# A change to a kernel

A Trainium2 kernel in raw Bass. Each change is traced through the code before it is run; then its result is given, and at the end why.

## The inputs

From the reference program:

~~~python
kernel_name = 'mk_lm_tower_d1_tok_ids256_r4_b8b5ad'
~~~

The reference program's inputs, by name, type and shape:

~~~text
x: int32 [8, 2048]
L0_tok_freq_bands: float32 [32]
L0_tok_w1: float32 [64, 128]
L0_tok_b1: float32 [128]
L0_tok_gamma: float32 [128]
L0_tok_beta: float32 [128]
L0_tok_w2: float32 [128, 64]
L0_tok_b2: float32 [64]
L0_attn_slow_W: float32 [1296, 64]
L0_attn_out_W: float32 [64, 256]
L0_attn_ln_g: float32 [64]
L0_attn_ln_b: float32 [64]
L0_ffn_gate_w: float32 [64, 16]
L0_ffn_gate_b: float32 [16]
L0_ffn_w1: float32 [16, 64, 128]
L0_ffn_b1: float32 [16, 128]
L0_ffn_w2: float32 [16, 128, 64]
L0_ffn_b2: float32 [16, 64]
L0_ffn_gamma: float32 [64]
L0_ffn_beta: float32 [64]
~~~

## The kernel

This version passes the check below. Parts that the changes do not touch are left out, as marked.

~~~python
from contextlib import ExitStack
from itertools import chain, islice
import concourse.bass as bass
from concourse import mybir
P = 128
ROWS, T = 8, 2048
NT = T // P
D = 64
BINS = 32
HID = 128
H, DH = 8, 32
HH = H // 2
H_EXPS = 2 * (ROWS - 1)
HD = H * DH
E, F = 16, 128
# ... lines 16 to 21 left out
RSQRT = 2 + 3 * NEWTON
NORM = 7 + RSQRT
BIG = 3.0e38
TC = T // P
GROUPS = 2
GROWS = ROWS // GROUPS
# ... lines 28 to 30 left out
CHUNK = 2
CHUNKS = E // CHUNK
GB_SLOTS = 2
F32 = mybir.dt.float32
I32 = mybir.dt.int32
ALU = mybir.AluOpType
# ... lines 37 to 62 stand in the diff
        NT: ring_order(True, False, False)}
STEPS = dict(setup=20 + RSQRT + ROWS + 8, encode=9 + RSQRT, front=NORM + 6 + RSQRT, mix=6, dots=2, elu=5, rkprep=2, rksum=4, rdots=15,
             back=NORM + 2, gates=19, init=2, delta=14, rdelta=13, rec0=74, rec1=74, tail=NORM + 5)
def is_first(t):
    return isinstance(t, int) and t == 0
def fill(t, what, i=0):
    start = len(RING[-1]) + len(RING[0])
    if isinstance(t, int):
        start = {-1: 0, 0: len(RING[-1]), NT: start + len(FULL) * (NT - 2) + len(RING[NT - 1])}.get(
            t, start + len(FULL) * (t - 1))
        return start + RING.get(t, FULL).index((what, i))
    return t * len(FULL) + (start - len(FULL) + FULL.index((what, i)))
def parity(t, what, i=0):
    return fill(t if isinstance(t, int) else 2, what, i) % 2
class Stage:
    def __init__(self, eng, sem, name, tile):
        self.eng, self.sem, self.name, self.n = eng, sem, name, 0
        self.base = tile * STEPS[name]
    def did(self, ins):
        ins.then_inc(self.sem, 1)
        self.n += 1
    def settle(self):
        self.eng.wait_ge(self.sem, self.base + self.n)
    def then(self, ins):
        self.did(ins)
        self.settle()
# ... lines 89 to 102 stand in the diff
    return 4 + 10 * i
def REC_Z(i):
    return 1 if i == 0 else REC_P2(i - 1) + 1
def REC_EXP(i):
    return REC_P2(i) + 3
def wait(eng, sem, value):
    if not (isinstance(value, int) and value <= 0):
        eng.wait_ge(sem, value)
def build(nc, x, freq, tw1, tb1, tgam, tbet, tw2, tb2, slow, outw, lng, lnb, gw, gate_bias, fw1, fb1, fw2, fb2,
          fgam, fbet, dft_d, phase_d, ident_d, rank_d, out):
    ctx = ExitStack()
    with ctx:
        def sb(name, shape, dt=F32):
            return ctx.enter_context(nc.sbuf_tensor(name, shape, dt))
        def sem(name):
            return ctx.enter_context(nc.semaphore(name))
        def bank(name):
            return ctx.enter_context(nc.psum_tensor(name, [P, 512], F32))
        vec_ps = bank("vec_ps")
        l1_pair = ctx.enter_context(nc.psum_tensor("l1_pair", [P, GROUPS, 512], F32))
        l1_ps = [l1_pair[:, a, :] for a in range(GROUPS)]
        h_ps = [bank(f"h_ps{i}") for i in range(2)]
        ring_ps = [bank(f"ring_ps{i}") for i in range(2)]
        y_ps = bank("y_ps")
# ... lines 127 to 131 left out
        KQC, VC, RVC, RKC = 0, 2 * HD, 3 * HD + 2 * H, 4 * HD + 2 * H
# ... lines 133 to 137 left out
        w2 = sb("w2", [F, E, D])
        b2rows = sb("b2rows", [P, ROWS, D])
        gamb = sb("gamb", [P, 2, D])
        kqT = sb("kqT", [P, 2, GRAMS, 1 + SLOTS, GROUP])
        exT = sb("exT", [P, 2, GRAMS, ROWS, GROUP])
        last_kq = sb("last_kq", [P, 2, P])
        head_sum = sb("head_sum", [P, HL])
        raw = sb("raw", [P, ROWS, H, SLOTS])
# ... lines 146 to 151 left out
        rv = sb("rv", [P, H, ROWS, DH])
# ... lines 153 to 176 left out
        oT = sb("oT", [P, ROWS // 2, P])
        st = sb("st", [P, 8, ROWS])
        xf = sb("xf", [P, ROWS, D])
        xT = sb("xT", [P, 512])
        lg = sb("lg", [P, 6, ROWS, E])
# ... lines 182 to 194 stand in the diff
        phase = prod[0:FEATS].rearrange("p h s d -> p (h s d)")[:, 0:T + 2 * P]
        phase_now = hs[0:FEATS].rearrange("p s h d -> p (s h d)")[:, 0:2 * P]
        flat_v = v[:].rearrange("p h s d -> p (h s d)")
        flat_rv = rv[:].rearrange("p h s d -> p (h s d)")
        flat_ru = ru[:].rearrange("p h s d -> p (h s d)")
        flat_kq = kqT[:].rearrange("p c g s n -> p (c g s n)")
# ... lines 201 to 245 left out
        v_did = {name: sem("v_" + name) for name in STEPS if name != "setup"}
        ring_full = sem("ring_full")
        ring_taken = sem("ring_taken")
# ... lines 249 to 254 left out
        gb_loaded = [sem(f"gb_loaded{i}") for i in range(GB_SLOTS)]
        gx_ready = sem("gx_ready")
        l1_done = sem("l1_done")
        hT_ready = sem("hT_ready")
        l2_done = sem("l2_done")
        y_copied = sem("y_copied")
        z_summed = [sem(f"z_summed{i}") for i in range(2)]
        h_summed = [sem(f"h_summed{i}") for i in range(2)]
        hs_copied = [sem(f"hs_copied{i}") for i in range(2)]
# ... lines 264 to 270 stand in the diff
        def row(a):
            return a.rearrange("(a n) -> a n", a=1)
        def col(a):
# ... lines 274 to 276 left out
        def done(eng, stage, tiles):
            for name in ("rec0", "rec1") if stage == "rec" else (stage,):
                wait(eng, v_did[name], tiles * STEPS[name])
        @block.sync
        def _(sp):
            n = [0]
            def load(dst, src):
                sp.dma_start(dst, src).then_inc(loaded, 16)
# ... lines 285 to 311 left out
            load(w2[:], fw2.rearrange("e f h -> f e h"))
# ... lines 313 to 315 left out
            sp.wait_ge(b2_cleared, 1)
            for r in range(ROWS):
                q, a = r // GROUPS, r % GROUPS
# ... lines 319 to 343 stand in the diff
                        sp.wait_ge(gx_ready, t * E + CHUNK * (c - GB_SLOTS + 1))
                    for a in range(GROUPS):
                        sp.dma_start(gb[slot][a * D:(a + 1) * D],
                                     of_t[a:a + 1, c * CHUNK:(c + 1) * CHUNK, :].broadcast_to([D, CHUNK, 512])
                                     ).then_inc(gb_loaded[slot], 16)
            def store(t):
                sp.wait_ge(v_did["tail"], t * STEPS["tail"] + STEPS["tail"])
                sp.dma_start(out[:, bass.ds(t * P, P), :].rearrange("b p d -> p b d"), of_tile(t)).then_inc(out_stored, 16)
            move_grams(0)
            for t in range(NT + 1):
                if t > 0:
# ... lines 355 to 362 stand in the diff
            pool.memset(b2rows[:], 0.0).then_inc(b2_cleared, 1)
            def gate_inputs(t):
                pool.wait_ge(ring_taken, fill(t + 1, "xfT", 1) + 1)
                for e in range(E):
                    c, slot = e // CHUNK, e // CHUNK % GB_SLOTS
                    if e % CHUNK == 0:
                        per_tile = 16 * GROUPS * CHUNKS // GB_SLOTS
                        pool.wait_ge(gb_loaded[slot], t * per_tile + 16 * GROUPS * (c // GB_SLOTS + 1))
                    if e >= 2 or not is_first(t):
                        pool.wait_ge(l1_done, t * E + (e - 1))
                    pool.tensor_tensor(gx[e % 2][:], xT[:], gb[slot][:, e % CHUNK, :], ALU.mult).then_inc(gx_ready, 1)
# ... lines 374 to 379 left out
        def _(dve):
# ... lines 381 to 385 left out
            def run(steps):
                for _ in steps:
                    pass
            def weave(main, side, n):
                for _ in main:
                    for _ in range(n):
                        next(side, None)
# ... lines 393 to 467 left out
            for half in range(GROUPS):
                rows = slice(half * D, (half + 1) * D)
# ... lines 470 to 497 left out
            def front(t):
# ... lines 499 to 511 left out
                if not is_first(t):
                    dve.wait_ge(ring_full, fill(t - 2, "oT") + 1)
# ... lines 514 to 516 left out
            def elu(t):
                a = stage("elu", t)
                for p in range(4):
                    kind, c = p // 2, p % 2
                    dve.wait_ge(ring_taken, fill(t - 1, "kq", 2 * p + 1) + 1)
                    some = kqT[:, c, :, 1 + kind * ROWS:1 + (kind + 1) * ROWS, :]
# ... lines 523 to 529 stand in the diff
            def mix(t):
# ... lines 531 to 538 stand in the diff
                a.did(V.reciprocal(mk[:, :, ROWS:], raw[:, 0, :, ROWS:]))
                yield
                a.settle()
# ... lines 542 to 549 left out
            def dot(t):
                a = stage("dots", t)
                m = ROWS - 1
                a.did(V.tensor_tensor(dots[:, :, 0:m, :].rearrange("p h i s -> p i h s"), raw[:, 1:],
                                      mk[:].unsqueeze(1).broadcast_to([P, m, H, SLOTS]), ALU.mult))
                yield
                a.did(V.tensor_tensor(dots[:, :, m, SLOTS - 1], raw_last[:], mk[:, :, SLOTS - 1], ALU.mult))
                yield
                a.close()
            def init(t):
                a = stage("init", t)
                dve.wait_ge(ring_taken, fill(t - 1, "rv", ROWS // 2 - 1) + 1)
# ... lines 562 to 566 left out
            def rk_prep(t):
                a = stage("rkprep", t)
                dve.wait_ge(ring_taken, fill(t, "rk", ROWS // 2 - 1) + 1)
# ... lines 570 to 575 left out
            def rk_sum(t):
                a = stage("rksum", t)
                dve.wait_ge(rk_exp, t + 1)
                a.did(V.tensor_reduce(rkm[:], rk[:, :, 1:, :], AX, ALU.add))
                yield
                a.settle()
                a.did(V.reciprocal(rks[:], rkm[:]))
                yield
                a.settle()
                a.did(V.tensor_tensor(rub[:], rks[:], br[:, :, 1, :].rearrange("p s h -> p h s"), ALU.mult))
                yield
                a.settle()
                a.did(V.scalar_tensor_tensor(out=nrb[:], in0=rub[:], scalar=-1.0, in1=rks[:], op0=ALU.mult, op1=ALU.mult))
                yield
                a.close()
            def r_dot(t):
                a = stage("rdots", t)
                if not is_first(t):
                    dve.wait_ge(ring_full, fill(t, "hsT", ROWS // 2 - 1) + 1)
                for i in range(ROWS - 1):
                    m = ROWS - 1 - i
                    a.did(V.tensor_tensor(rprod[:, :, 0:m, :], rk[:, :, i + 2:, :],
                                           rk[:, :, i + 1:i + 2, :].broadcast_to([P, H, m, DH]), ALU.mult))
                    yield
                    a.settle()
                    a.did(V.tensor_reduce(rdots[:, :, i, i + 1:], rprod[:, :, 0:m, :], AX, ALU.add))
                    yield
                    a.settle()
                a.did(V.tensor_tensor(rdots[:], rdots[:], nrb[:].unsqueeze(2).broadcast_to([P, H, ROWS, ROWS]), ALU.mult))
                yield
                a.settle()
                a.close()
            def delta(t):
                a = stage("delta", t)
                for half in range(2):
                    wait(dve, h_summed[half], t * ROWS)
                for l in range(ROWS - 1, 0, -1):
                    m = ROWS - l
                    a.did(V.tensor_tensor(prod[:, :, 0:l, 0:m],
                                          dots[:, :, 0:l, l:l + 1].broadcast_to([P, H, l, m]),
                                          dots[:, :, l:l + 1, ROWS + l:].broadcast_to([P, H, l, m]), ALU.mult))
                    yield
                    a.settle()
                    a.did(V.tensor_tensor(dots[:, :, 0:l, ROWS + l:], dots[:, :, 0:l, ROWS + l:],
                                          prod[:, :, 0:l, 0:m], ALU.add))
                    yield
                    a.settle()
                a.close()
            def r_delta(t):
                a = stage("rdelta", t)
                a.did(V.memset(rdots[:].rearrange("p h i j -> p h (i j)")[:, :, 0::ROWS + 1], 1.0))
                for j in range(1, ROWS - 1):
                    m = ROWS - 1 - j
                    a.did(V.tensor_tensor(rprod[:, :, 0:j, 0:m],
                                          rdots[:, :, 0:j, j:j + 1].broadcast_to([P, H, j, m]),
                                          rdots[:, :, j:j + 1, j + 1:].broadcast_to([P, H, j, m]), ALU.mult))
                    yield
                    a.settle()
                    a.did(V.tensor_tensor(rdots[:, :, 0:j, j + 1:], rdots[:, :, 0:j, j + 1:], rprod[:, :, 0:j, 0:m],
                                          ALU.add))
                    yield
                    a.settle()
                a.close()
# ... lines 639 to 698 left out
            def back(t):
                a = stage("back", t)
                dve.wait_ge(vec_full, t * 3 + 1)
                a.did(V.tensor_tensor(hb[:], of_tile(t), vec_ps[:].rearrange("p (b d) -> p b d", b=ROWS), ALU.add))
                yield
                a.settle()
                yield from norm(a, hb[:])
                a.did(V.tensor_tensor(xf[:], cen[:], over_d(st[:, 3]), ALU.mult))
                a.close()
            def gates(t):
# ... lines 709 to 751 left out
                if not is_first(t):
                    dve.wait_ge(ring_full, fill(t, "gT") + 1)
# ... lines 754 to 757 left out
            def tail(t):
                a = stage("tail", t)
                dve.wait_ge(vec_full, t * 3 + 3)
                a.did(V.tensor_tensor(cen[:], vec_ps[:].rearrange("p (b d) -> p b d", b=ROWS), xf[:], ALU.add))
                yield
                a.settle()
                yield from norm(a, cen[:])
                a.did(V.tensor_tensor(sqr[:], cen[:], over_d(st[:, 3]), ALU.mult))
                yield
                a.settle()
                a.did(V.tensor_tensor(sqr[:], sqr[:], gamb[:, 0, :].unsqueeze(1).broadcast_to([P, ROWS, D]), ALU.mult))
                yield
                a.settle()
                a.did(V.tensor_tensor(sqr[:], sqr[:], gamb[:, 1, :].unsqueeze(1).broadcast_to([P, ROWS, D]), ALU.add))
                yield
                a.settle()
# ... lines 774 to 812 stand in the diff
            run(elu(0))
            iteration(0)
            iteration(1)
            with dve.Fori(2, NT - 2) as t:
# ... lines 817 to 822 stand in the diff
        @block.tensor
        def _(pe):
            T_ = nc.tensor
            pe.wait_ge(loaded, 16 * N_LOADS)
            pe.wait_ge(setup_steps, 7)
            for part in range(2):
                for c in range(TC):
                    mm = T_.matmul(vec_ps[0:3 * BINS, part * ROWS:(part + 1) * ROWS],
                                   dft[:, c, part * 3 * BINS:(part + 1) * 3 * BINS], sig[:, :, c],
                                   start=(c == 0), stop=(c == TC - 1))
            mm.then_inc(bins_summed, 1)
            for c in range(SLOW_CHUNKS):
                wait(pe, slow_copied, c - 1)
                T_.transpose(ring_ps[c % 2][:, 0:SLOW_CHUNK], slow_raw[:, c].rearrange("p a d -> p (a d)"),
                             ident[0:SLOW_CHUNK, 0:SLOW_CHUNK]).then_inc(slow_turned, 1)
            for c in range(4):
                some = (b1_row, b1_row2)[c // 2][:, 512 * (c % 2):512 * (c % 2) + 512]
                ps = (l1_ps[0], l1_ps[1], h_ps[0][:], h_ps[1][:])[c]
                T_.matmul(ps, mean_of, w1[0:D, 4 * c:4 * c + 4, :].rearrange("p e f -> p (e f)"), start=True, stop=False)
                T_.matmul(ps, minus_of, some, start=False, stop=True).then_inc(ffn_centred, 1)
            T_.matmul(y_ps[:, 0:E], mean_of, gate_w[0:D], start=True, stop=False)
            T_.matmul(y_ps[:, 0:E], minus_of, gate_b, start=False, stop=True).then_inc(ffn_centred, 1)
            pe.wait_ge(slow_copied, SLOW_CHUNKS)
            for c in range(2):
                mm = T_.transpose(ring_ps[0][:, c * D:(c + 1) * D], outw_raw[:, c * P:(c + 1) * P], ident[0:D, 0:D])
            mm.then_inc(outw_turned, 1)
# ... lines 849 to 853 left out
            def turn(s, k):
                wait(pe, hid_gelu, PARTS * s + (k - 1))
                for b in range(4):
                    mm = T_.transpose(h_ps[k % 2][:, b * P:(b + 1) * P], hn_enc[:, 512 * k + b * P:512 * k + (b + 1) * P],
                                      ident[:])
                mm.then_inc(hid_turned, 1)
            def tokens(s, k):
# ... lines 861 to 863 left out
                for b in range(4):
                    r = 4 * (k % 2) + b
                    mm = T_.matmul(token_ps[k // 2][:, r * D:(r + 1) * D],
                                   ge_enc[:, 512 * (k % 2) + b * P:512 * (k % 2) + (b + 1) * P], w2e, start=True, stop=True)
                mm.then_inc(token_summed, 1)
            def encode(s):
                pe.wait_ge(v_did["encode"], s * STEPS["encode"] + STEPS["encode"])
# ... lines 871 to 877 left out
            pe.wait_ge(setup_steps, STEPS["setup"])
# ... lines 879 to 883 left out
            def event(t, what, i, write):
                wait(pe, ring_taken, fill(t, what, i) - 1)
                write(ring_ps[parity(t, what, i)]).then_inc(ring_full, 1)
# ... lines 887 to 890 left out
            def o_turned(t):
                done(pe, "front", t + 1)
                def write(ps):
                    for c in range(ROWS // 2):
                        mm = T_.transpose(ps[:, c * P:(c + 1) * P],
                                          onorm[:, 2 * c:2 * c + 2, :].rearrange("p b d -> p (b d)"), ident[:])
                    return mm
# ... lines 898 to 906 stand in the diff
                else:
                    pair(t - 1, "rv", i, RVC)
            def keys(t, p):
                c0 = KQC + p * P
                for a in range(2):
                    wait(pe, ring_taken, fill(t - 1, "kq", 2 * p + a) - 1)
                for a in range(2):
                    rows = slice(a * D, (a + 1) * D)
                    T_.matmul(ring_ps[parity(t - 1, "kq", 2 * p + a)][:], slowT[rows, c0:c0 + P],
                              oT[rows].rearrange("p q n -> p (q n)"), start=True, stop=True).then_inc(ring_full, 1)
            def values(ps, t, r):
                mm = project(ps, 0, r, VC, HD + 2 * H)
                if r == ROWS - 1:
                    pe.wait_ge(v_did["elu"], t * STEPS["elu"] + STEPS["elu"])
                    for c in range(2):
# ... lines 922 to 942 stand in the diff
                    project(ps, 0, r, c0, HD)
                    return project(ps, HD, r + 2, c0, HD)
                event(t, what, i, write)
            def h_turned(t):
                for i in range(ROWS // 2):
                    for half in range(2):
                        pe.wait_ge(hs_copied[half], t * ROWS + (2 * i + 2))
                    def write(ps):
                        for k in range(4):
                            r, c = 2 * i + k // 2, k % 2
                            mm = T_.transpose(ps[:, k * P:(k + 1) * P],
# ... lines 954 to 956 left out
                pe.wait_ge(ring_taken, fill(t + 1, "hsT", ROWS // 2 - 1) + 1)
                if is_first(t):
                    pe.wait_ge(token_stored, NT)
                else:
                    pe.wait_ge(v_did["tail"], (t - 1) * STEPS["tail"] + 1)
                for r in range(ROWS):
                    for c in range(2):
# ... lines 964 to 970 stand in the diff
                        for k in range(2):
                            q = 2 * i + k
                            mm = T_.transpose(ps[:, k * P:(k + 1) * P],
# ... lines 974 to 979 stand in the diff
                                   start=True, stop=True)
                mm.then_inc(vec_full, 1)
                done(pe, "gates", t + 1)
                event(t + 1, "gT", 0, lambda ps: T_.transpose(ps[:, 0:P], g[:].rearrange("p e a q -> p (e a q)"), ident[:]))
            def recurrence(t, last):
                def summed(half, src, m, last):
                    for j in range(m):
                        mm = T_.matmul(h_ps[half][:, 0:HH * DH], ident[:], src[:, half * HH:(half + 1) * HH, j, :],
                                       start=(j == 0 and not last), stop=(j == m - 1 and last), skip_group_check=True)
                    return mm
                for i in range(ROWS):
                    for half in range(2):
                        pe.wait_ge(v_did[f"rec{half}"], t * STEPS[f"rec{half}"] + REC_Z(i))
                        wait(pe, hs_copied[half], t * ROWS + i)
                        summed(half, zprod, i + 1, False).then_inc(z_summed[half], 1)
                    for half in range(2):
                        pe.wait_ge(v_did[f"rec{half}"], t * STEPS[f"rec{half}"] + REC_P2(i))
                        summed(half, prod, i + 1, True).then_inc(h_summed[half], 1)
                    if not is_first(t):
                        experts(t - 1, *slots_beside(i))
# ... lines 1000 to 1016 stand in the diff
                        mm.then_inc(l1_done, 1)
                    e = slot - 1
                    if e < 0:
                        continue
                    pe.wait_ge(hT_ready, t * E + (e + 1))
                    if e == 0:
                        wait(pe, y_copied, t)
                        if is_first(t):
# ... lines 1025 to 1031 stand in the diff
                        for q in range(GROWS):
                            for a in range(GROUPS):
                                T_.matmul(y_ps[a * D:(a + 1) * D, q * P:(q + 1) * P], b2rows[:, GROUPS * q + a, :], gT[:],
                                          start=False, stop=False, skip_group_check=True)
            def y_turned(t):
                pe.wait_ge(y_copied, t + 1)
                pe.wait_ge(v_did["gates"], t * STEPS["gates"] + 1)
                for q in range(GROWS):
                    mm = T_.transpose(vec_ps[:, q * P:(q + 1) * P], ysb[:, q * P:(q + 1) * P], ident[:])
                mm.then_inc(vec_full, 1)
            def iteration(t):
                first, last = is_first(t), isinstance(t, int) and t == NT - 1
                if not first:
# ... lines 1045 to 1058 stand in the diff
            iteration(1)
            with pe.Fori(2, NT - 1) as t:
# ... lines 1061 to 1067 stand in the diff
        def _(act):
            S = nc.scalar
            act.wait_ge(loaded, 16 * N_LOADS)
            for c in range(SLOW_CHUNKS):
                act.wait_ge(slow_turned, c + 1)
                S.copy(slowT_raw[:, c * SLOW_CHUNK:(c + 1) * SLOW_CHUNK], ring_ps[c % 2][:, 0:SLOW_CHUNK]).then_inc(slow_copied, 1)
# ... lines 1074 to 1080 left out
            for dst, src in sorts:
                S.copy(dst, src).then_inc(slow_sorted, 1)
            act.wait_ge(outw_turned, 1)
            S.copy(outT[:].rearrange("p c d -> p (c d)"), ring_ps[0][:, 0:2 * D]).then_inc(slow_sorted, 1)
            assert len(sorts) + 1 == SORTS
            def copy_phases(s):
                S.copy(phase_now, phase[:, bass.ds(s * 2 * P, 2 * P)]).then_inc(phase_copied, 1)
            def squares(s):
                for k in range(PARTS):
                    act.wait_ge(hid_summed, PARTS * s + (k + 1))
                    S.activation(sq_enc[:, 512 * k:512 * k + 512], hid_ps[k], ACT.Square).then_inc(hid_squared, 1)
                copy_phases(s + 1)
            def encode(s):
                if not (isinstance(s, int) and s == PAIRS - 1):
                    squares(s + 1)
                for k in range(PARTS):
                    act.wait_ge(hid_turned, PARTS * s + (k + 1))
                    wait(act, token_summed, PARTS * s + (k - 1))
# ... lines 1099 to 1108 left out
            def take(t, what, i, copies):
                act.wait_ge(ring_full, fill(t, what, i) + 1)
                q = None
                for f in copies(ring_ps[parity(t, what, i)]):
                    q = f()
                q.then_inc(ring_taken, 1)
            def o_taken(t):
                take(t - 1, "oT", 0, lambda ps: [lambda: S.activation(
                    oT[:].rearrange("p c n -> p (c n)"), ps[:], ACT.Identity, bias=lngb[:, 1:2], scale=lngb[:, 0:1])])
            def ahead_taken(t, what, r):
                def v_copies(ps):
                    copies = [lambda: S.activation(be[:, r].rearrange("p a h -> p (a h)"), ps[:, HD:HD + 2 * H],
                                                   ACT.Exp, scale=-1.0),
                              lambda: S.copy(v[:, :, r, :], ps[:, 0:HD].rearrange("p (h d) -> p h d", h=H))]
                    if r == ROWS - 1:
                        copies.insert(0, lambda: S.copy(raw_last[:], ps[:, HD + 2 * H:HD + 3 * H]))
# ... lines 1125 to 1161 stand in the diff
                    dst[:, :, lo:lo + 3:2, :].rearrange("p h s d -> p s h d"),
                    ps[:].rearrange("p (s h d) -> p s h d", s=2, h=H))])
            def rk_taken(t):
# ... lines 1165 to 1167 left out
            def rk_exps(t):
                act.wait_ge(v_did["rkprep"], t * STEPS["rkprep"] + STEPS["rkprep"])
                S.activation(rk[:, :, 1:, :], rk[:, :, 1:, :], ACT.Exp).then_inc(rk_exp, 1)
# ... lines 1171 to 1174 left out
            def xf_taken(t):
                for i in range(2):
                    take(t + 1, "xfT", i, lambda ps: [lambda: S.add(
                        xT[:, 2 * i * P:2 * (i + 1) * P], ps[:, 0:2 * P], 1.0)])
            def gates_taken(t):
                act.wait_ge(v_did["gates"], t * STEPS["gates"] + GATE_EXP)
                S.activation(gt[:, 5], gt[:, 4], ACT.Exp).then_inc(gate_exp, 1)
                wait(act, g_stored, t * 16)
# ... lines 1183 to 1195 stand in the diff
            def iteration(t):
                last = isinstance(t, int) and t == NT - 1
                first = is_first(t)
# ... lines 1199 to 1213 stand in the diff
                    for half in range(2):
                        if i < ROWS - 1:
                            act.wait_ge(v_did[f"rec{half}"], t * STEPS[f"rec{half}"] + REC_EXP(i))
                            part = eh[:, half * HH:(half + 1) * HH]
                            S.activation(part, part, ACT.Exp).then_inc(h_exp, 1)
                        else:
                            act.wait_ge(h_summed[half], t * ROWS + ROWS)
                        S.copy(hs[:, i, half * HH:(half + 1) * HH],
                               h_ps[half][:, 0:HH * DH].rearrange("p (h d) -> p h d", h=HH)).then_inc(hs_copied[half], 1)
                    if not first:
                        experts(t - 1, *slots_beside(i))
# ... lines 1225 to 1234 stand in the diff
            iteration(1)
            with act.Fori(2, NT - 1) as t:
                iteration(t)
# ... lines 1238 to 1241 left out
            experts(NT - 1)
# ... lines 1243 to 1274 left out
~~~

## The check

Each version is built for the chip and then run in the instruction-level simulator with its race detector on. The run must end, and the outputs must be finite and agree with the reference within bounds. A version can fail by a data race, a semaphore race, a deadlock, NaN or inf, wrong values, a read of memory that it has not written, or a refusal by the build. The simulator fills memory that was never written with NaN and refuses most reads of bytes that still belong to an earlier tile. The race detector takes semaphore waits and drains, with what follows from them, as order. Queue order serves between TensorE's matmuls and transposes, except in the row-tile case below; on another engine it does not order a compute instruction's write after an earlier compute instruction's read, whatever the distance. It also counts as data races, when nothing orders them, two engines on one PSUM bank and 32-partition quadrant, reads included; two matmuls from different row tiles of one tiling mode into one bank and quadrant; and two Pool instructions in which different Q7 cores both read or both write the same 16 partitions, the cores being counted from each operand's start partition. A wait on an engine's compute instruction covers its earlier compute instructions. Most reads of SBUF or PSUM bytes last written under another tensor's name are refused, padding included.

## Change 1, to the kernel above

~~~diff
--- before.py
+++ after.py
@@ -37,26 +37,29 @@
 ACT = mybir.ActivationFunctionType
 AX = mybir.AxisListType.X
 BACK1 = [("hsT", i) for i in range(ROWS // 2)]
-BACK2 = [("xfT", 0), ("xfT", 1), ("gT", 0)]
-BESIDE = [[("kq", 0)],
-          [("kq", 1), ("v", 0)],
-          [("kq", 2), ("v", 1)],
-          [("kq", 3), ("v", 2)],
-          [("gram", 0), ("gram", 1), ("v", 3), ("rv", 0)],
-          [("gram", 2), ("gram", 3), ("gram", 4), ("v", 4), ("rv", 1)],
-          [("gram", 5), ("gram", 6), ("gram", 7), ("v", 5), ("rv", 2)],
-          [("v", 6), ("v", 7), ("rv", 3)]]
+KEYS1 = [("oT", 0)] + [("kq", i) for i in range(6)]
+XF = [("xfT", 0), ("xfT", 1)]
+KEYS2 = [("kq", 6), ("kq", 7)]
+GT = [("gT", 0)]
+BESIDE = [[("v", 0), ("v", 1), ("rv", 0)],
+          [("v", 2), ("v", 3), ("rv", 1)],
+          [("gram", 0), ("v", 4)],
+          [("gram", 1), ("v", 5)],
+          [("gram", 2), ("v", 6)],
+          [("gram", 3), ("v", 7)],
+          [("rv", 2), ("rv", 3)],
+          []]
 def fills_of(what, i):
-    return [(what, 2 * i), (what, 2 * i + 1)] if what in ("kq", "gram") else [(what, i)]
+    return [(what, 2 * i), (what, 2 * i + 1)] if what == "gram" else [(what, i)]
 AHEAD = [one for step in BESIDE for what, i in step for one in fills_of(what, i)]
-SLOTS_BESIDE = [1, 1, 1, 1, 0, 0, 0, 0]
+SLOTS_BESIDE = [1, 1, 2, 1, 2, 1, 1, 0]
 FFN_BEFORE = FFN_SLOTS - sum(SLOTS_BESIDE)
 def slots_beside(i):
     lo = FFN_BEFORE + sum(SLOTS_BESIDE[:i])
     return lo, lo + SLOTS_BESIDE[i]
 OWN = [("rk", i) for i in range(ROWS // 2)]
 def ring_order(back, own, ahead):
-    return BACK1 * back + OWN * own + BACK2 * back + [("oT", 0)] * ahead + AHEAD * ahead
+    return BACK1 * back + OWN * own + KEYS1 * ahead + XF * back + KEYS2 * ahead + GT * back + AHEAD * ahead
 FULL = ring_order(True, True, True)
 assert len(FULL) % 2 == 0
 RING = {-1: ring_order(False, False, True), 0: ring_order(False, True, True), NT - 1: ring_order(True, True, False),
@@ -89,14 +92,16 @@
     def close(self):
         self.settle()
         assert self.n == STEPS[self.name], (self.name, self.n)
-GROUP = 16
+GROUP = 8
 GRAMS = P // GROUP
+HALF_GRAMS = GRAMS // 2
+UNITS = 4
+PER_UNIT = HALF_GRAMS // UNITS
 HL = H // 2
 SLOTS = 2 * ROWS
-GRAM_DMA = 16 * GROUP
-ELU_AT = {15: 1, 24: 1, 33: 1, 36: 2}
-Y_ROW = 4
-TAIL_FROM = 48
+MOVES = 16 * GROUP * UNITS
+LOADS = 16 * ROWS
+ELU_AT = {1: 1, 4: 1, 7: 1, 10: 2}
 GATE_EXP = 13
 SORTS = 8
 def REC_P2(i):
@@ -182,13 +187,11 @@
         gt = sb("gt", [P, 8, ROWS])
         g = sb("g", [P, E, GROUPS, GROWS])
         gT = sb("gT", [P, P])
-        gb_all = sb("gb_all", [P, GB_SLOTS, CHUNK, 512])
-        gb = [gb_all[:, i] for i in range(GB_SLOTS)]
+        gb = [sb(f"gb{i}", [P, CHUNK, 512]) for i in range(GB_SLOTS)]
         gx = [sb(f"gx{i}", [P, 512]) for i in range(2)]
-        hT_all = sb("hT_all", [F, 2, GROUPS, 512])
-        hT = [hT_all[:, i] for i in range(2)]
-        gram = [gb_all[:].rearrange("p i e n -> p (i e n)").rearrange("p (n h s) -> p n h s", n=GROUP, h=H),
-                hT_all[:].rearrange("p i a n -> p (i a n)").rearrange("p (n h s) -> p n h s", n=GROUP, h=H)]
+        hT = [sb(f"hT{i}", [F, GROUPS, 512]) for i in range(2)]
+        gram = exT[:].rearrange("p e g s n -> p (e g s n)").rearrange("p (n j m) -> p n j m", n=GROUP, j=PER_UNIT)
+        gram_rows = nc.dram_tensor("gram_rows", (GRAMS, ROWS, HALF_GRAMS, H * SLOTS), F32, kind="Internal").ap()
         hb = sb("hb", [P, ROWS, D])
         ysb = gx[0]
         g_rows = nc.dram_tensor("g_rows", (E * ROWS, P), F32, kind="Internal").ap()
@@ -264,7 +267,8 @@
         ones_set = sem("ones_set")
         gram_full = sem("gram_full")
         gram_copied = sem("gram_copied")
-        gram_moved = [sem(f"gram_moved{i}") for i in range(2)]
+        gram_moved = sem("gram_moved")
+        raw_loaded = sem("raw_loaded")
         out_stored = sem("out_stored")
         block = ctx.enter_context(nc.Block())
         N_LOADS = 31
@@ -319,25 +323,24 @@
                 at = a * GROWS + q
                 sp.dma_start(b2rows[at:at + (E - 1) * ROWS + 1:ROWS, r, :], fb2).then_inc(b2_loaded, 16)
             def move_grams(t):
+                wait(sp, raw_loaded, t * LOADS)
+                for u in range(UNITS):
+                    sp.wait_ge(gram_copied, 2 * (t * UNITS + u) + 2)
+                    sp.wait_ge(ring_taken, fill(t - 1, "gram", 2 * u + 1) + 1)
+                    for n in range(GROUP):
+                        sp.dma_start(gram_rows[2 * n:2 * n + 2, :, PER_UNIT * u:PER_UNIT * (u + 1), :].rearrange(
+                            "a s j m -> (a s) (j m)"), gram[n::GROUP, n].rearrange("p j m -> p (j m)")
+                            ).then_inc(gram_moved, 16)
+                sp.wait_ge(gram_moved, t * MOVES + MOVES)
                 wait(sp, v_did["dots"], t * STEPS["dots"])
-                for gg in range(GRAMS):
-                    sp.wait_ge(gram_copied, 2 * (t * GRAMS + gg) + 2)
-                    sp.wait_ge(ring_taken, fill(t - 1, "gram", 2 * gg + 1) + 1)
-                    for n in range(GROUP):
-                        tok = gg * GROUP + n
-                        sp.dma_start(raw[tok:tok + 1].rearrange("p i h s -> p i (h s)"),
-                                     gram[gg % 2][n::GROUP, n].rearrange("p h s -> p (h s)")
-                                     ).then_inc(gram_moved[gg % 2], 16)
-            def grams_moved(tiles):
-                for half in range(2):
-                    wait(sp, gram_moved[half], tiles * GRAM_DMA * GRAMS // 2)
+                for i in range(ROWS):
+                    sp.dma_start(raw[:, i].rearrange("p h s -> p (h s)"), gram_rows[:, i]).then_inc(raw_loaded, 16)
             def gate_rows(t):
                 sp.wait_ge(ring_taken, fill(t + 1, "gT") + 1)
                 wait(sp, gx_ready, t * E)
                 sp.dma_start(g_rows, gT[:]).then_inc(g_stored, 16)
                 sp.wait_ge(g_stored, t * 16 + 16)
                 of_t = g_rows.rearrange("(e a q) p -> a e (q p)", e=E, a=GROUPS)
-                grams_moved(min(t + 2, NT))
                 for c in range(CHUNKS):
                     slot = c % GB_SLOTS
                     if c >= GB_SLOTS or not is_first(t):
@@ -355,8 +358,9 @@
                     gate_rows(t - 1)
                 if t < NT - 1:
                     move_grams(t + 1)
-                if t > 0:
-                    store(t - 1)
+                if t > 1:
+                    store(t - 2)
+            store(NT - 1)
             sp.wait_ge(out_stored, 16 * NT)
         @block.gpsimd
         def _(pool):
@@ -523,7 +527,7 @@
                     a.did(V.scalar_tensor_tensor(out=some, in0=exT[:, p % 2], scalar=1.0, in1=some, op0=ALU.min, op1=ALU.add))
                     yield
                 a.settle()
-                a.did(V.tensor_tensor(last_kq[:].rearrange("p c (g n) -> p c g n", g=GRAMS), kqT[:, :, :, ROWS, :],
+                a.did(V.tensor_tensor(last_kq[:].rearrange("p c (n g) -> p c g n", g=GRAMS), kqT[:, :, :, ROWS, :],
                                       kqT[:, :, :, SLOTS, :], ALU.mult))
                 yield
                 a.close()
@@ -531,8 +535,7 @@
                 a = stage("mix", t)
                 dve.wait_ge(ring_taken, fill(t - 1, "v", ROWS - 1) + 1)
                 a.did(V.tensor_scalar(be[:], be[:], 1.0, None, ALU.add))
-                for half in range(2):
-                    dve.wait_ge(gram_moved[half], t * (GRAM_DMA * GRAMS // 2) + GRAM_DMA * GRAMS // 2)
+                dve.wait_ge(raw_loaded, t * LOADS + LOADS)
                 a.did(V.reciprocal(ik[:], raw[:, 0, :, 0:ROWS]))
                 a.settle()
                 a.did(V.reciprocal(br[:], be[:]))
@@ -774,39 +777,31 @@
                 a.did(V.tensor_tensor(of_tile(t), sqr[:], hb[:], ALU.add))
                 a.close()
             def iteration(t):
-                first = is_first(t)
+                first, second = is_first(t), isinstance(t, int) and t == 1
                 ahead = not isinstance(t, int) or t < NT - 2
                 last = isinstance(t, int) and t == NT - 1
-                mixing = chain(mix(t), dot(t))
                 starting = init(t)
-                small = chain(islice(starting, 1), rk_sum(t), starting, r_dot(t), r_delta(t))
+                small = chain(mix(t), dot(t), delta(t), islice(starting, 1), rk_sum(t), starting, r_dot(t), r_delta(t))
                 if first:
-                    run(mixing)
                     run(rk_prep(t))
-                    weave(delta(t), small, 1)
                 else:
-                    run(mixing)
-                    before = back(t - 1)
-                    weave(delta(t), before, 1)
-                    run(before)
+                    if not second:
+                        run(tail(t - 2))
+                    weave(back(t - 1), small, 1)
                     run(rk_prep(t))
                     weave(gates(t - 1), small, 1)
                 run(small)
                 halves = rec(t, 0), rec(t, 1)
-                before, after = iter(() if first else tail(t - 1)), iter(front(t + 2) if ahead else ())
+                after = iter(front(t + 2) if ahead else ())
                 keys = iter(() if last else elu(t + 1))
                 for k, _ in enumerate(halves[0]):
                     next(halves[1], None)
                     for _ in range(ELU_AT.get(k, 0)):
                         next(keys, None)
-                    if k < TAIL_FROM:
-                        next(after, None)
-                    else:
-                        next(before, None)
+                    next(after, None)
                 run(halves[1])
                 run(keys)
                 run(after)
-                run(before)
             V.memset(kqT[:, :, :, 0, :], 1.0).then_inc(ones_set, 1)
             run(front(0))
             run(front(1))
@@ -817,6 +812,7 @@
                 iteration(t)
             iteration(NT - 2)
             iteration(NT - 1)
+            run(tail(NT - 2))
             run(back(NT - 1))
             run(gates(NT - 1))
             run(tail(NT - 1))
@@ -898,9 +894,7 @@
                 event(t - 1, "oT", 0, write)
                 pe.wait_ge(ring_taken, fill(t - 1, "oT") + 1)
             def ahead(t, what, i):
-                if what == "kq":
-                    keys(t, i)
-                elif what == "gram":
+                if what == "gram":
                     gram_of(t, i)
                 elif what == "v":
                     event(t - 1, "v", i, lambda ps: values(ps, t, i))
@@ -922,21 +916,26 @@
                         at = HD + 2 * H + c * HL
                         mm = T_.matmul(ps[:, at:at + HL], last_kq[:, c, :], head_sum[:], start=True, stop=True)
                 return mm
-            def gram_of(t, gg):
+            def gram_of(t, u):
                 if is_first(t):
                     pe.wait_ge(ones_set, 1)
                 pe.wait_ge(v_did["elu"], t * STEPS["elu"] + 4)
-                wait(pe, gram_copied, 2 * (t * GRAMS + gg))
+                wait(pe, gram_copied, 2 * (t * UNITS + u))
                 for a in range(2):
-                    wait(pe, ring_taken, fill(t - 1, "gram", 2 * gg + a) - 1)
-                banks = l1_ps + [ring_ps[parity(t - 1, "gram", 2 * gg + a)][:] for a in range(2)]
-                for c in range(2):
-                    for hl in range(HL):
-                        rows = slice(hl * DH, (hl + 1) * DH)
-                        mm = T_.matmul(banks[hl][:, c * SLOTS * GROUP:(c + 1) * SLOTS * GROUP], kqT[rows, c, gg, 0:ROWS, :].rearrange("k s n -> k (s n)"),
-                                       kqT[rows, c, gg, 1:, :].rearrange("k s n -> k (s n)"), start=True, stop=True)
-                        if c == 1:
-                            mm.then_inc(gram_full if hl < 2 else ring_full, 1)
+                    wait(pe, ring_taken, fill(t - 1, "gram", 2 * u + a) - 1)
+                banks = l1_ps + [ring_ps[parity(t - 1, "gram", 2 * u + a)][:] for a in range(2)]
+                for j in range(PER_UNIT):
+                    for c in range(2):
+                        at = (2 * j + c) * SLOTS * GROUP
+                        for a in range(2):
+                            gg = a * HALF_GRAMS + PER_UNIT * u + j
+                            for hl in range(HL):
+                                rows = slice(hl * DH, (hl + 1) * DH)
+                                mm = T_.matmul(banks[hl][a * D:(a + 1) * D, at:at + SLOTS * GROUP],
+                                               kqT[rows, c, gg, 0:ROWS, :].rearrange("k s n -> k (s n)"),
+                                               kqT[rows, c, gg, 1:, :].rearrange("k s n -> k (s n)"), start=True, stop=True)
+                                if (j, c, a) == (PER_UNIT - 1, 1, 1):
+                                    mm.then_inc(gram_full if hl < 2 else ring_full, 1)
             def pair(t, what, i, c0):
                 r = 4 * (i // 2) + i % 2
                 def write(ps):
@@ -964,7 +963,7 @@
                         mm = T_.matmul(vec_ps[:, r * D:(r + 1) * D], hsT[:, 2 * r + c, :], outT[:, c, :],
                                        start=(c == 0), stop=(c == 1))
                 mm.then_inc(vec_full, 1)
-            def gate_logits(t):
+            def gate_logits(t, last):
                 done(pe, "back", t + 1)
                 for i in range(2):
                     def write(ps):
@@ -974,6 +973,8 @@
                                               xf[:, GROUPS * q:GROUPS * (q + 1), :].rearrange("p b d -> p (b d)"), ident[:])
                         return mm
                     event(t + 1, "xfT", i, write)
+                if not last:
+                    keys(t + 2, 3)
                 pe.wait_ge(ring_taken, fill(t + 1, "xfT", 1) + 1)
                 for q in range(GROWS):
                     mm = T_.matmul(vec_ps[:, q * GROUPS * E:(q + 1) * GROUPS * E], xT[:, q * P:(q + 1) * P], gate2[:],
@@ -1000,17 +1001,19 @@
                     if not last:
                         for one in BESIDE[i]:
                             ahead(t + 1, *one)
-                    if not is_first(t) and i == Y_ROW:
-                        y_turned(t - 1)
+            def grams_before(t, slot):
+                if isinstance(t, int) and t >= NT - 2:
+                    return NT * (2 * UNITS)
+                steps = [i for i in range(ROWS) if slots_beside(i)[0] <= slot]
+                units = [u for i in steps[:-1] for what, u in BESIDE[i] if what == "gram"]
+                return (t + 2) * (2 * UNITS) + 2 * len(units)
             def experts(t, lo=0, hi=FFN_SLOTS):
                 for slot in range(lo, hi):
                     e = slot
-                    if e == 0:
-                        tiles = min(t + 2, NT) if isinstance(t, int) else t + 2
-                        pe.wait_ge(gram_copied, tiles * (2 * GRAMS))
                     if e < E:
                         pe.wait_ge(gx_ready, t * E + (e + 1))
                         wait(pe, hT_ready, t * E + e)
+                        pe.wait_ge(gram_copied, grams_before(t, slot))
                         for a in range(GROUPS):
                             rows = slice(a * D, (a + 1) * D)
                             mm = T_.matmul(l1_ps[a], w1[rows, e, :], gx[e % 2][rows, :], start=True, stop=True)
@@ -1025,7 +1028,7 @@
                             pe.wait_ge(b2_loaded, 16 * ROWS)
                         pe.wait_ge(ring_taken, fill(t + 1, "gT") + 1)
                     for a in range(GROUPS):
-                        mm = T_.matmul(y_ps[a * D:(a + 1) * D, :], w2[:, e, :], hT[e % 2][:, a], start=(e == 0),
+                        mm = T_.matmul(y_ps[a * D:(a + 1) * D, :], w2[:, e, :], hT[e % 2][:, a, :], start=(e == 0),
                                        stop=(e == E - 1), skip_group_check=True)
                     mm.then_inc(l2_done, 1)
                     if e == 0:
@@ -1045,14 +1048,22 @@
                     h_turned(t - 1)
                 for i in range(ROWS // 2):
                     pair(t, "rk", i, RKC)
-                if not first:
-                    gate_logits(t - 1)
-                    experts(t - 1, 0, FFN_BEFORE)
                 if not last:
                     o_turned(t + 1)
+                    for p in range(3):
+                        keys(t + 1, p)
+                if not first:
+                    gate_logits(t - 1, last)
+                    experts(t - 1, 0, FFN_BEFORE)
+                else:
+                    keys(t + 1, 3)
                 recurrence(t, last)
+                if not first:
+                    y_turned(t - 1)
             pe.wait_ge(slow_sorted, SORTS)
             o_turned(0)
+            for p in range(4):
+                keys(0, p)
             for one in sum(BESIDE, []):
                 ahead(0, *one)
             iteration(0)
@@ -1061,7 +1072,7 @@
                 iteration(t)
             iteration(NT - 1)
             h_turned(NT - 1)
-            gate_logits(NT - 1)
+            gate_logits(NT - 1, True)
             experts(NT - 1)
             y_turned(NT - 1)
         @block.scalar
@@ -1125,37 +1136,33 @@
                     return copies
                 if what == "rv":
                     pair_taken(t - 1, "rv", r, rv, 0)
-                elif what == "kq":
-                    keys_taken(t, r)
                 elif what == "gram":
                     gram_taken(t, r)
                 else:
                     take(t - 1, what, r, v_copies)
             def keys_taken(t, p):
                 kind, c = p // 2, p % 2
-                wait(act, v_did["elu"], t * STEPS["elu"] + (p - 1) if p >= 2 else t * STEPS["elu"])
+                if p >= 2:
+                    act.wait_ge(v_did["elu"], t * STEPS["elu"] + (p - 1))
+                else:
+                    wait(act, gram_moved, t * MOVES)
                 for a in range(2):
                     slot0 = 1 + kind * ROWS + a
                     take(t - 1, "kq", 2 * p + a, lambda ps: [
                         lambda: S.activation(exT[:, p % 2, :, a::2, :].rearrange("p g q n -> p q g n"),
-                                             ps[:].rearrange("p (q g n) -> p q g n", q=GROWS, g=GRAMS), ACT.Exp),
+                                             ps[:].rearrange("p (q n g) -> p q g n", q=GROWS, g=GRAMS), ACT.Exp),
                         lambda: S.activation(kqT[:, c, :, slot0:slot0 + ROWS - 1:2, :].rearrange("p g q n -> p q g n"),
-                                             ps[:].rearrange("p (q g n) -> p q g n", q=GROWS, g=GRAMS), ACT.Relu)])
-            def gram_taken(t, gg):
-                if gg >= 2:
-                    act.wait_ge(gram_moved[gg % 2], t * (GRAM_DMA * GRAMS // 2) + GRAM_DMA * (gg // 2))
+                                             ps[:].rearrange("p (q n g) -> p q g n", q=GROWS, g=GRAMS), ACT.Relu)])
+            def gram_taken(t, u):
+                wait(act, gram_moved, t * MOVES + 16 * GROUP * u)
                 def turned(ps, hl):
-                    return (gram[gg % 2].rearrange("p n (c k) s -> p k n c s", c=2)[:, hl],
-                            ps.rearrange("p (c s n) -> p n c s", c=2, s=SLOTS))
+                    return (gram.rearrange("p n j (c k s) -> p k n (j c) s", c=2, k=HL)[:, hl],
+                            ps.rearrange("p (jc s n) -> p n jc s", s=SLOTS, n=GROUP))
                 for hl in range(2):
-                    act.wait_ge(gram_full, 2 * (t * GRAMS + gg) + (hl + 1))
-                    if gg == 0 and hl == 0:
-                        wait(act, gx_ready, (t - 1) * E)
-                    if gg == 1 and hl == 0:
-                        wait(act, l2_done, (t - 1) * E)
+                    act.wait_ge(gram_full, 2 * (t * UNITS + u) + (hl + 1))
                     S.copy(*turned(l1_ps[hl], hl)).then_inc(gram_copied, 1)
                 for a in range(2):
-                    take(t - 1, "gram", 2 * gg + a, lambda ps: [lambda: S.copy(*turned(ps[:], 2 + a))])
+                    take(t - 1, "gram", 2 * u + a, lambda ps: [lambda: S.copy(*turned(ps[:], 2 + a))])
             def pair_taken(t, what, i, dst, slot0):
                 lo = slot0 + 4 * (i // 2) + i % 2
                 take(t, what, i, lambda ps: [lambda: S.copy(
@@ -1183,13 +1190,10 @@
                 take(t + 1, "gT", 0, lambda ps: [lambda: S.copy(gT[:], ps[:, 0:P])])
             def experts(t, lo=0, hi=FFN_SLOTS):
                 for e in range(lo, min(hi, E)):
-                    if e == 0:
-                        tiles = min(t + 2, NT) if isinstance(t, int) else t + 2
-                        act.wait_ge(gram_moved[1], tiles * (GRAM_DMA * GRAMS // 2))
                     act.wait_ge(l1_done, t * E + (e + 1))
                     if e >= 2 or not is_first(t):
                         act.wait_ge(l2_done, t * E + (e - 1))
-                    S.activation(hT[e % 2], l1_pair[:], ACT.Relu).then_inc(hT_ready, 1)
+                    S.activation(hT[e % 2][:], l1_pair[:], ACT.Relu).then_inc(hT_ready, 1)
             def y_taken(t):
                 act.wait_ge(l2_done, t * E + E)
                 S.copy(ysb[:], y_ps[:]).then_inc(y_copied, 1)
@@ -1199,15 +1203,19 @@
                 if not first:
                     h_taken(t - 1)
                 rk_taken(t)
+                if not last:
+                    o_taken(t + 1)
+                    for p in range(3):
+                        keys_taken(t + 1, p)
                 if not first:
                     xf_taken(t - 1)
                 rk_exps(t)
+                if not last:
+                    keys_taken(t + 1, 3)
                 if not first:
                     gates_taken(t - 1)
-                if not first:
                     experts(t - 1, 0, FFN_BEFORE)
                 if not last:
-                    o_taken(t + 1)
                     done(act, "dots", t + 1)
                     done(act, "init", t + 1)
                 for i in range(ROWS):
@@ -1225,10 +1233,12 @@
                     if not last:
                         for one in BESIDE[i]:
                             ahead_taken(t + 1, *one)
-                    if not first and i == Y_ROW:
-                        y_taken(t - 1)
+                if not first:
+                    y_taken(t - 1)
             act.wait_ge(slow_sorted, SORTS)
             o_taken(0)
+            for p in range(4):
+                keys_taken(0, p)
             for one in sum(BESIDE, []):
                 ahead_taken(0, *one)
             iteration(0)
~~~

### Trace

1. Hunks in order.
 - Ring tables: BACK2 splits into XF and GT; KEYS1 = oT plus kq 0..5, KEYS2 = kq 6, 7; BESIDE loses kq and has 4 gram units; SLOTS_BESIDE sums to 9.
 - Constants: GROUP 8, GRAMS 16, HALF_GRAMS 8, UNITS 4, PER_UNIT 2, MOVES 512, LOADS 128, new ELU_AT.
 - Buffers: gb and hT become separate tensors, gram aliases exT, DRAM gram_rows is new.
 - Semaphores: one gram_moved, new raw_loaded.
 - sync: move_grams goes through DRAM; grams_moved is removed; store is delayed a tile.
 - DVE: last_kq order, mix wait, iteration order with tail(t-2).
 - PE: gram_of, gate_logits, grams_before, experts, iteration.
 - ACT: keys_taken, gram_taken, experts, iteration.

2. Ring counts. BACK1 4, OWN 4, KEYS1 7, XF 2, KEYS2 2, GT 1, AHEAD 8 v + 4 rv + 8 gram = 20. FULL = 40, even. The old FULL was 4+4+3+1+8+8+16+4 = 48. PE issues h_turned (4), rk (4), oT, keys 0..2 (kq 0..5), xfT 0, 1, keys 3 (kq 6, 7), gT, beside. For t=0: rk, oT, kq 0..5, kq 6, 7 and ahead match. For NT-1: hsT, rk, xfT, gT match. ACT takes hsT, rk, oT, kq 0..5, xfT, kq 6, 7, gT in the same order. At the end, h_turned(NT-1) uses RING[NT], back only: hsT, xfT, gT. The order agrees.

3. Tile labels in keys. gate_logits(t-1) calls keys(t+1, 3), whose fills are labelled t. The xfT event is labelled (t-1)+1 = t. Both are iteration t. gate_logits waits ring_taken for xfT 1 after keys, and ACT takes xfT before kq 6, so that is consistent.

4. Does ACT block before taking kq 6? keys_taken(t+1, 2) waits for elu count (t+1)*5+1, and keys_taken(t+1, 3) for +2. Elu(t+1) has 4 steps plus last_kq. On DVE, elu(t+1) yields only inside the rec loop of iteration t, behind run(rk_prep(t)), gates(t-1) and small. ACT, however, executes keys_taken(t+1, 2) in iteration t before xf_taken(t-1) and rk_exps(t). Can elu step 1 of t+1 have happened by then?
 DVE iteration t, for t=0: small = mix, dot, delta, init, rk_sum and so on. run(rk_prep(0)); then run(small) reaches rk_sum, which waits rk_exp >= 1. ACT reaches rk_exps(0) only after keys_taken(1, 0), (1, 1), (1, 2). keys_taken(1, 2) has p=2: act.wait_ge(v_did["elu"], 1*5 + 1 = 6). After the printed run(elu(0)) v_did["elu"] is 5. The sixth increment comes from elu(1), whose generator `keys` is advanced only after run(small), first in the rec loop of iteration(0).

5. Is elu advanced anywhere else? ELU_AT = {1: 1, ...} is used only within `for k, _ in enumerate(halves[0])`. The printed iteration creates `keys = iter(() if last else elu(t + 1))` after run(small). Stage elu has STEPS 5: four scalar_tensor_tensor plus last_kq, and the base is t*5. keys_taken's wait for p=2 is t*STEPS + 1, meaning elu step p=0 of the same tile is done, because exT[:, 0] is reused. Does ACT hit it early? Three things fix the answer: DVE iteration(0) runs rk_prep(0), then `run(small)`, and only then the rec loop with `next(keys, None)`. ACT iteration(0) runs rk_taken(0), o_taken(1), keys_taken(1, 0), (1, 1), (1, 2), then rk_exps(0).

6. Following the two queues at t=0.
 - ACT at keys_taken(1, 2): `act.wait_ge(v_did["elu"], t * STEPS["elu"] + (p - 1))` = 5 + 1 = 6. The value is 5 from `run(elu(0))`.
 - DVE in small reaches rk_sum(0): `dve.wait_ge(rk_exp, t + 1)` = 1. The only printed increment of rk_exp is in rk_exps(0), after ACT's blocked wait.
 - Elu(1) step 0 lies behind this wait in DVE's instruction order.
 Each engine waits for the other. Before the change, keys_taken ran beside the recurrence, after rk_exps(0), while DVE was in rec with ELU_AT 15 onward. That slack is what the move removes.

7. Could iteration(0) on DVE escape through weaving? With first true there is no weave: `run(rk_prep(t))`, then `run(small)` to exhaustion. The chain has mix, dot, delta, one init step, rk_sum, so rk_sum is always emitted before rec. A middle trip, t=5, has the same order: rk_sum(5) in small waits rk_exp 6, ACT waits elu 6*5+1 = 31, and elu(6) sits in rec. In a middle trip gates(t-1) also needs the xfT takes that ACT makes after keys_taken. The cycle does not depend on timing.

8. Does anything stop earlier? Preamble: keys_taken(0, 2) waits elu 1, which `run(elu(0))` gives after kq 0 and 1 are taken. keys(0, p) on PE waits only ring_taken. Gram units: gram_of(0, u) waits elu 4 and ones_set. sync's move_grams(0) waits gram_copied 2, 4, 6, 8, and ACT's gram_taken(0, u) waits gram_moved 128u. Unit u's moves are issued only after unit u's copies, so 128u can be met only by the earlier units. DVE mix(0) waits raw_loaded 128, reachable.

9. Layout of the new gram. exT holds 2*16*8*8 = 2048 fp32 per partition; gram 8*2*128 = 2048 matches. PSUM columns: (2j+c)*128, last end 512, one bank. Partitions a*64 + s*8 + n; `gram[n::GROUP, n]` takes 16 partitions as (a s). The DRAM row is 2n+a, inner index 2u+j, so token = 16n + 8a + 2u + j = 16n + gg, as "(q n g)" has it. last_kq uses the same order. Within one unit each bank hl receives only row tile hl, so there no two row tiles share a bank. The load of `gram_rows[:, i]`, [16, 8, 128], into [128, 128] differs in shape but not in count, as the old raw move [1, 8, 128] from [8, 128] did.

10. exT reuse: gram writes follow gram_full, hence elu step 4; keys_taken(t, 0) waits gram_moved t*512, so the next exponentials follow all moves. That suspicion closes. grams_before(0, slot): FFN_BEFORE = FFN_SLOTS - 9, and its highest requirement counts only units issued in earlier recurrence steps. It adds no earlier block.

11. Weighing. The layout, ring order and WAR waits on the gram path hold. The cycle between ACT's wait for elu 6 and DVE's wait for rk_exp 1 is certain on every schedule and met in iteration(0), before any output is stored. The forecast is a deadlock.

Verdict before the run: it deadlocks (chance of passing: 4 in 100).

### Result

The version deadlocked.

~~~text
DeadlockException: Deadlock detected!
simulate(): machine quiescent with 17 timeline(s) still parked — deadlock:
  core 0 I-1388: parked on SemWait { wait: SyncWait { sync_type: semaphore, id: 134, ant_name: Some("ring_taken"), wait_mode: sem_ge_imm, wait_value: Some(79), wait_reg: None }, receive_overhead_ns: 8 }
  core 0 I-143: parked on SemWait { wait: SyncWait { sync_type: semaphore, id: 156, ant_name: Some("gram_copied"), wait_mode: sem_ge_imm, wait_value: Some(10), wait_reg: None }, receive_overhead_ns: 0 }
  core 0 I-2050: parked on SemWait { wait: SyncWait { sync_type: semaphore, id: 136, ant_name: Some("rk_exp"), wait_mode: sem_ge_imm, wait_value: Some(1), wait_reg: None }, receive_overhead_ns: 7 }
[cut]
~~~

## Trying a fix

Steps 4 to 6 found it: DVE's parked `rk_exp` wait for 1 is `rk_sum(0)`, while ACT's wait for elu 6 falls in the cut part. Two elu steps must precede `rk_sum`. Separately, `gram_of` now overwrites `l1_ps` without awaiting the last expert's `hT_ready`.

~~~diff
--- before.py
+++ after.py
@@ -783,5 +783,7 @@
                 starting = init(t)
                 small = chain(mix(t), dot(t), delta(t), islice(starting, 1), rk_sum(t), starting, r_dot(t), r_delta(t))
+                keys = iter(() if last else elu(t + 1))
                 if first:
+                    run(islice(keys, 2))
                     run(rk_prep(t))
                 else:
@@ -789,4 +791,5 @@
                         run(tail(t - 2))
                     weave(back(t - 1), small, 1)
+                    run(islice(keys, 2))
                     run(rk_prep(t))
                     weave(gates(t - 1), small, 1)
@@ -794,5 +797,4 @@
                 halves = rec(t, 0), rec(t, 1)
                 after = iter(front(t + 2) if ahead else ())
-                keys = iter(() if last else elu(t + 1))
                 for k, _ in enumerate(halves[0]):
                     next(halves[1], None)
@@ -922,4 +924,7 @@
                 pe.wait_ge(v_did["elu"], t * STEPS["elu"] + 4)
                 wait(pe, gram_copied, 2 * (t * UNITS + u))
+                if not (isinstance(t, int) and t < 2):
+                    step = next(i for i in range(ROWS) if ("gram", u) in BESIDE[i])
+                    pe.wait_ge(hT_ready, (t - 2) * E + min(slots_beside(step)[1], E))
                 for a in range(2):
                     wait(pe, ring_taken, fill(t - 1, "gram", 2 * u + a) - 1)
~~~

Elu steps 0 and 1 need only keys 0 and 1, which ACT takes without elu; their counts then release keys 2 and 3 before `rk_exps` and `gates_taken` matter. The added `hT_ready` wait orders ACT's read of `l1_pair` before the gram matmuls, and ACT issues that read before its gram copies. The remaining risk is the weave of `back` reaching `rk_sum` early, which depends on left-out yields. Passing is likely. Chance of passing: 70 in 100.

The patched version passed the check.

The run confirms that the build, the order of waits and the values hold; the patched version was not run on a chip. "Two elu steps must precede `rk_sum`" is too strong: `keys_taken(t + 1, 3)` stands after `rk_exps`, so there only the first must. The second frees `gates_taken` in later trips. The patch cures the cycle, giving up those two steps' overlap with `rec`. No run tested the `hT_ready` hunk alone.

## Why change 1 failed

The deciding rule is in the code: each queue issues its waits in order, so two queues stop for good when each waits for an increment that stands behind the other's wait. A chip would be harmed too (not run), since the Trainium skill's page on debugging hangs lists unsatisfiable semaphore waits as a cause.

The trace in hindsight. Steps 4 to 6 decided it, with both waits correctly counted.

Step 11 is false in "WAR waits on the gram path hold". `gram_of` writes `l1_ps` with no wait on `hT_ready`. The expert loop waits only for the previous slot's read, and the `ring_taken` waits reach only fills of earlier steps. For t >= 2 the last slot beside the same step may therefore still be unread by ACT. The patched version adds `pe.wait_ge(hT_ready, ...)`. No run reported that race, and the trace never named it.

The failing run left the layout of step 9 untested; the patched version keeps those lines, and its outputs agree with the reference. Step 7's remark on `gates` rests on left-out lines.

To carry over. When a change moves a consumer's semaphore wait earlier on one in-order queue, find where the other engine emits the awaited increment, and check that nothing before it waits on work now behind the moved wait. When PSUM banks are shared in a new interleaving, check each writer against the other user's last unread result.
